# A change to a kernel

A Trainium2 kernel in raw Bass. Each change is traced through the code before it is run; then its result is given, and at the end why.

## The inputs

From the reference program:

~~~python
kernel_name = 'mk_adj_ffn_d4_adj_r2_6a4dfa'
~~~

The reference program's inputs, by name, type and shape:

~~~text
x: float32 [64, 128, 128]
adj: float32 [64, 128, 128]
L0_gnn_w_se: float32 [3, 128]
L0_gnn_b_se: float32 [3]
L0_gnn_conv1_w: float32 [128, 128, 1]
L0_gnn_bn1_g: float32 [128]
L0_gnn_bn1_b: float32 [128]
L0_gnn_bn1_m: float32 [128]
L0_gnn_bn1_v: float32 [128]
L0_gnn_conv2_w: float32 [128, 128, 17]
L0_gnn_bn2_g: float32 [128]
L0_gnn_bn2_b: float32 [128]
L0_gnn_bn2_m: float32 [128]
L0_gnn_bn2_v: float32 [128]
L0_gnn_w_msg: float32 [128, 128]
L0_gnn_b_msg: float32 [128]
L0_gnn_w_ih: float32 [384, 256]
L0_gnn_b_ih: float32 [384]
L0_gnn_w_hh: float32 [384, 128]
L0_gnn_b_hh: float32 [384]
L0_ffn_Wg: float32 [128, 8]
L0_ffn_bg: float32 [8]
L0_ffn_W1: float32 [8, 128, 256]
L0_ffn_b1: float32 [8, 256]
L0_ffn_W2: float32 [8, 256, 128]
L0_ffn_b2: float32 [8, 128]
L1_gnn_W_w: float32 [128, 128]
L1_gnn_W_b: float32 [128]
L1_gnn_A: float32 [128, 128]
L1_gnn_gate_w: float32 [1, 256]
L1_gnn_gate_b: float32 [1]
L1_ffn_router_w1: float32 [128, 64]
L1_ffn_router_b1: float32 [64]
L1_ffn_router_w2: float32 [64, 6]
L1_ffn_router_b2: float32 [6]
L1_ffn_expert_w1: float32 [6, 128, 128]
L1_ffn_expert_b1: float32 [6, 128]
L1_ffn_expert_w2: float32 [6, 128, 128]
L1_ffn_expert_b2: float32 [6, 128]
L1_ffn_expert_w3: float32 [6, 128, 128]
L1_ffn_expert_b3: float32 [6, 128]
L2_gnn_Wv: float32 [128, 128]
L2_gnn_bv: float32 [128]
L2_gnn_Wk: float32 [128, 128]
L2_gnn_bk: float32 [128]
L2_gnn_Wq: float32 [128, 128]
L2_gnn_bq: float32 [128]
L2_gnn_Wo: float32 [128, 128]
L2_gnn_bo: float32 [128]
L2_ffn_Wq_pk: float32 [128, 1024]
L2_ffn_pk_keys: float32 [2, 128, 8, 64]
L2_ffn_Wq: float32 [128, 1024]
L2_ffn_keys_table: float32 [131072, 128]
L2_ffn_values_table: float32 [131072, 128]
L2_ffn_Wo: float32 [1024, 128]
L3_gnn_eps: float32 [1]
L3_gnn_W1: float32 [128, 256]
L3_gnn_b1: float32 [256]
L3_gnn_W2: float32 [256, 128]
L3_gnn_b2: float32 [128]
L3_ffn_Wr: float32 [128, 8]
L3_ffn_br: float32 [8]
L3_ffn_ln_g: float32 [8, 128]
L3_ffn_ln_b: float32 [8, 128]
L3_ffn_W1: float32 [8, 128, 512]
L3_ffn_b1: float32 [8, 512]
L3_ffn_W2: float32 [8, 512, 128]
L3_ffn_b2: float32 [8, 128]
~~~

## The kernel

This version passes the check below. Parts that the changes do not touch are left out, as marked.

~~~python
from contextlib import ExitStack
import concourse.bass as bass
from concourse import mybir
F32 = mybir.dt.float32
U32 = mybir.dt.uint32
ALU = mybir.AluOpType
ACT = mybir.ActivationFunctionType
AXX = mybir.AxisListType.X
P = 128
# ... lines 10 to 16 stand in the diff
TOPK = 16
# ... lines 18 to 30 stand in the diff
CODE_RECTS = [(0, 1, 0, 8), (1, 1, 0, 4), (2, 2, 0, 2), (4, 4, 0, 1),
              (0, 1, 8, 8), (1, 1, 4, 4), (2, 1, 2, 3), (3, 1, 2, 2), (4, 1, 1, 2), (5, 3, 1, 1), (8, 8, 0, 1)]
def pairs_of(rects):
    return [(i, j) for i0, ni, j0, nj in rects for i in range(i0, i0 + ni) for j in range(j0, j0 + nj)]
CAND = len(pairs_of(CAND_RECTS))
CAND_HALF = len([1 for i, j in pairs_of(CAND_RECTS) if (i + 1) * (j + 1) <= HALF])
CODE = 2 * NUM_KV
# ... lines 38 to 45 left out
ROWS = [("bmsg", P), ("bg", 8), ("g1b", P), ("rb2", 6), ("bv", P), ("bo", P), ("g3b2", P), ("br", 8)]
def offsets(parts):
    at, out = 0, {}
# ... lines 49 to 52 left out
class Steps:
    def __init__(self, sem, names, base):
        self.sem = sem
        self.value = {n: base + k + 1 for k, n in enumerate(names)}
    def at(self, name):
        return self.value[name]
class Group:
    def __init__(self, number, first, size):
        self.number, self.first, self.size = number, first, size
        self.tiles = range(first, first + size)
def build(nc, x_d, adj_d, table_d, wbig_d, cols_d, rows_d, b2_d, out_d):
# ... lines 64 to 66 left out
    with ExitStack() as ctx:
        def sb(name, shape, dt=F32):
            return ctx.enter_context(nc.sbuf_tensor(name, shape, dt))[:]
        w_first = woff["f0wg"][0]
        weights_in = ctx.enter_context(nc.semaphore("weights_in"))
        sems = []
        def sem(name):
            sems.append(ctx.enter_context(nc.semaphore(name)))
# ... lines 75 to 81 stand in the diff
        head_base = sb("head_base", [P, HEADS])
        ones = sb("ones", [P, P])
        rows = sb("rows", [1, rn])
        eps_col = sb("eps_col", [P, 1])
        bn_scale = sb("bn_scale", [P, 2])
# ... lines 87 to 90 left out
        def W(name, a=0, n=None):
            o, size = woff[name]
            return wbig[:, o + a:o + (size if n is None else a + n)]
        def C(name, k=0, n=1):
            return cols[:, coff[name][0] + k:coff[name][0] + k + n]
        def R(name):
            o, n = roff[name]
            return rows[:, o:o + n]
        x_bufs = [sb(f"x{k}", [P, T]) for k in range(3)]
        adj_row_buf = sb("adj_row", [P, T])
        adjT_bufs = [sb(f"adjT{k}", [P, T]) for k in range(3)]
        xn_buf = sb("xn", [P, T])
        xnT_buf = sb("xnT", [P, T])
        xq_bufs = [sb(f"xq{k}", [P, T]) for k in range(2)]
        idx_cur = sb("idx_cur", [P, GRAPHS * PER_TILE], U32)
# ... lines 106 to 111 stand in the diff
        rstd_buf = sb("rstd", [P, GRAPHS])
        tmps = sb("tmps", [P, 7 * T])
        buf = [tmps[:, k * T:(k + 1) * T] for k in range(7)]
        h1pad_buf = sb("h1pad", [P, GRAPHS, P + 2 * PAD])
        sml_buf = [sb(f"sml{k}", [P, GRAPHS, 8]) for k in range(5)]
        idx8_buf = sb("idx8", [P, GRAPHS, 8], U32)
# ... lines 118 to 121 left out
        score = sb("score", [P, GRAPHS, 2, HEADS, TOPK])
        place = sb("place", [P, GRAPHS, 2, HEADS, TOPK], U32)
        placef = place.bitcast(F32)
        cand = buf[4][:, 0:HEADS * CAND].rearrange("p (h c) -> p h c", h=HEADS)
        fscore, pos, posf, fidx = (buf[6][:, k * PER_TILE:(k + 1) * PER_TILE].rearrange("p (h k) -> p h k", h=HEADS)
                                   for k in range(4))
        pos = pos.bitcast(U32)
        wsum = sb("wsum", [P, 2 * HEADS])
        simb_flat = simb.rearrange("p a b c -> p (a b c)")
        at_look = HEADS // 2 * HALF * CAND
        look_best = simb_flat[:, 0:HEADS * HALF * CAND_HALF].rearrange("p (h k c) -> p h k c", h=HEADS, k=HALF)
        look_rest = simb_flat[:, 0:at_look].rearrange("p (h k c) -> p h k c", h=HEADS // 2, k=HALF)
        candr = simb_flat[:, at_look:at_look + HEADS * CAND].rearrange("p (h c) -> p h c", h=HEADS)
# ... lines 135 to 137 left out
        at_max = sb("at_max", [P, HEADS])
        at_sum = sb("at_sum", [P, HEADS])
        banks = [ctx.enter_context(nc.psum_tensor(f"ps{k}", [P, 512], F32))[:] for k in range(8)]
        code = banks[5][:, 0:HEADS * CAND].rearrange("p (h c) -> p h c", h=HEADS)
        setup_in = sem("setup_in")
        setup_pool = sem("setup_pool")
        x_in = [sem(f"x_in{k}") for k in range(3)]
        adj_in = sem("adj_in")
        x_out = sem("x_out")
        dve_chain = sem("dve_chain")
# ... lines 148 to 153 stand in the diff
            for e, names in (("pe", pe), ("act", act), ("dve", dve)):
                key = f"{stage}_{e}"
                if key not in stage_sems:
                    stage_sems[key], stage_counts[key] = sem(key), 0
                out.append(Steps(stage_sems[key], names, stage_counts[key]))
                stage_counts[key] += len(names)
            return tuple(out)
        LN_P, LN_A, LN_D = ["xnT"], ["std", "xnT"], ["var", "xn"]
        def blocks_of(experts, blocks):
            return [(e, b) for e in range(experts) for b in range(blocks)]
        def moe_steps(stage, route_pe, route_act, route_dve, experts, blocks, layers):
            ks = blocks_of(experts, blocks)
# ... lines 166 to 173 left out
        def pe_order(ks):
            out = []
            for n in range(len(ks) + 1):
                if n < len(ks):
                    out.append(("h", *ks[n]))
                if n >= 1:
                    out.append(("acc", *ks[n - 1]))
            return out
        def pe_order_3layers(experts):
            out = []
            for n in range(experts + 2):
                if n < experts:
                    out.append(("h1", n))
                if 1 <= n <= experts:
                    out.append(("h2", n - 1))
                if n >= 2:
                    out.append(("acc", n - 2, 0))
            return out
        def act_order_3layers(experts):
            out = []
            for n in range(experts + 1):
                if n < experts:
                    out.append(("act1", n))
                if n >= 1:
                    out.append(("act", n - 1, 0))
# ... lines 199 to 204 left out
        def x_of(e, experts):
            return ("x", e) if e < experts - 1 else "x"
        lookup = [steps("lookup", [], ["w"], ["gap", "idx"]) for _ in range(B)]
        attend = [steps("attend", ["q0", "q1", "k0", "k1", "s0", "s1", "pT0", "pT1", "o0", "o1", "y"],
# ... lines 209 to 214 stand in the diff
            return adjT_bufs[gr.number % 3][:, 0:gr.size * P]
        def xq_of_group(gr):
            return xq_bufs[gr.number % 2][:, 0:gr.size * P]
        def v4(ap):
# ... lines 219 to 221 left out
        class Chain:
            def __init__(self, eng, s):
                self.eng, self.sem, self.n = eng, s, 0
# ... lines 225 to 230 left out
        def chunk(ap, k, n=P):
            return ap[:, k * n:(k + 1) * n]
        def lookup_slot(ap, t):
            return chunk(ap, t % GRAPHS, PER_TILE)
        def group_of(t):
            return next(gr for gr in groups if t in gr.tiles)
        def weights_act(act, t):
            Pe, A, D = lookup[t]
# ... lines 239 to 244 stand in the diff
                ins = nc.vector.tensor_tensor(dst[:, :, o:o + ni * nj].rearrange("p h (i j) -> p h i j", i=ni),
                                              a[:, :, i:i + ni].unsqueeze(3).to_broadcast([P, HEADS, ni, nj]),
                                              c[:, :, j:j + nj].unsqueeze(2).to_broadcast([P, HEADS, ni, nj]),
                                              ALU.add)
                o += ni * nj
            return ins
        def lookup_dve(dve, ch, fill, t, between=lambda s: None):
            Pe, A, D = lookup[t]
            g = t - group_of(t).first
# ... lines 254 to 256 left out
            nc.vector.tensor_tensor(code, code, C("rank", 0, CAND).unsqueeze(1).to_broadcast([P, HEADS, CAND]),
                                    ALU.add)
            for h in range(HEADS):
                ins = nc.vector.max(fscore[:, h, 0:8], cand[:, h, :])
            ch.link(ins)
            for h in range(HEADS):
                ins = nc.vector.match_replace(candr[:, h, :], fscore[:, h, 0:8], cand[:, h, :], LOW)
            ch.link(ins)
            for h in range(HEADS):
# ... lines 266 to 268 left out
            if t >= GRAPHS:
                dve.wait_ge(sums_done, (t - GRAPHS + 1) * PER_TILE)
            nc.vector.tensor_tensor(lookup_slot(wgt_cur, t).rearrange("p (h k) -> p h k", h=HEADS), fscore,
                                    fscore[:, :, 0:1].to_broadcast([P, HEADS, TOPK]), ALU.subtract)\
                .then_inc(D.sem, 1)
            between(0)
            for h in range(HEADS):
# ... lines 276 to 279 left out
            ch.link(nc.vector.tensor_scalar(posf, pos, float(CODE), None, ALU.mult))
            everyone, first, second = slice(0, HEADS), slice(0, HEADS // 2), slice(HEADS // 2, HEADS)
            for s, (hs, ks, look, n) in enumerate(((everyone, slice(0, HALF), look_best, CAND_HALF),
                                                   (first, slice(HALF, TOPK), look_rest, CAND),
                                                   (second, slice(HALF, TOPK), look_rest, CAND))):
# ... lines 285 to 302 left out
        def numbers_dve(dve, ch, g):
            nc.vector.tensor_copy(placef[:, g, 0], place[:, g, 0])
            ch.link(nc.vector.tensor_scalar(placef[:, g, 1], place[:, g, 1], float(NUM_KEYS), None, ALU.mult))
        def stages_of(gr):
# ... lines 307 to 323 left out
            F1 = moe_steps("l1ffn", ["rh", "gate"], ["rh", "exp", "exp2"], ["max", "gap"], 6, 1, 3)
# ... lines 325 to 327 left out
            G2 = steps("l2gnn", [*LN_P, "v", "q", "k", "s", "pT", "oT", "y"], [*LN_A, "v", "q", "k", "exp", "pT", "oT"],
                       [*LN_D, "s", "p", "x"])
            turns = [(g, p) for g in range(GRAPHS) for p in range(2)]
            PK = steps("search", [*LN_P, *[n for b in turns for n in (("q", *b), ("sim", *b, 0), ("sim", *b, 1))]],
                       [*LN_A, *[n for b in turns for n in (("q", *b), ("sim", *b))]],
                       [*LN_D, *[("top", *b) for b in turns]])
            G3 = steps("l3gnn", [*LN_P, "agg", "h0", "h1", "y"], [*LN_A, "h0", "h1"], [*LN_D, "h", "x"])
# ... lines 335 to 366 left out
            def l0gnn_pe(pe):
                Pe, A, D = G0
                pe.wait_ge(adj_in, 16 * (gr.number + 1))
# ... lines 370 to 397 left out
                mm(ps[4], chunk(W("whh"), 2), xnT, True, True).then_inc(Pe.sem, 1)
# ... lines 399 to 438 left out
            def l0gnn_dve(dve, ch, fill):
                Pe, A, D = G0
                dve.wait_ge(x_in[gr.number % 3], 16 * (gr.number // 3 + 1))
# ... lines 442 to 449 left out
                nc.vector.tensor_tensor(tmp[1], tmp[1], adjT, ALU.mult).then_inc(D.sem, 1)
# ... lines 451 to 455 left out
                nc.vector.tensor_tensor(tmp[6], ps[2], tmp[6], ALU.add).then_inc(D.sem, 1)
# ... lines 457 to 460 left out
                nc.vector.tensor_tensor(tmp[4], tmp[4], tmp[6], ALU.add).then_inc(D.sem, 1)
                fill(4)
                dve.wait_ge(Pe.sem, Pe.at("o"))
                nc.vector.tensor_tensor(x, x, ps[3], ALU.add).then_inc(D.sem, 1)
# ... lines 465 to 481 left out
            def bias_pe(pe, S, which, experts):
                Pe, A, D = S
                for g in range(GRAPHS):
                    ins = mm(tok(ps[4], g), tok(expert_wT[0:experts, :], g), b2[0:experts, which * P:(which + 1) * P],
                             True, True)
                ins.then_inc(Pe.sem, 1)
            def acc_pe(pe, S, e, b, blocks, hidden, w2, experts):
# ... lines 489 to 492 left out
                for g in range(GRAPHS):
                    ins = mm(tok(ps[2 + e % 2], g), tok(hidden, g), w2, b == 0 and g == 0, b == blocks - 1)
                ins.then_inc(Pe.sem, 1)
            def experts_pe(pe, S, experts, blocks, w1, w2, hidden, rhs):
                Pe, A, D = S
                ks = blocks_of(experts, blocks)
                for kind, e, b in pe_order(ks):
                    n = ks.index((e, b))
                    if kind == "h":
                        if n >= 2:
                            pe.wait_ge(A.sem, A.at(("act", *ks[n - 2])))
                        if rhs is not None and b == 0:
                            pe.wait_ge(D.sem, D.at(("xe", e)))
                        mm(ps[n % 2], chunk(w1, n), xnT if rhs is None else rhs[e % 2], True, True)\
                            .then_inc(Pe.sem, 1)
                    else:
                        acc_pe(pe, S, e, b, blocks, hidden[n % 3], chunk(w2, n), experts)
            def experts_act(act, S, experts, blocks, bias, hidden, some=None):
                Pe, A, D = S
                ks = blocks_of(experts, blocks)
                for n, (e, b) in enumerate(ks):
                    if some is not None and e not in some:
                        continue
                    act.wait_ge(Pe.sem, Pe.at(("h", e, b)))
# ... lines 517 to 522 stand in the diff
                    dve.wait_ge(Pe.sem, Pe.at("b"))
                    nc.vector.tensor_tensor(x, x, ps[4], ALU.add).then_inc(D.sem, 1)
                dve.wait_ge(Pe.sem, Pe.at(("acc", e, blocks - 1)))
                dve.wait_ge(D.sem, D.at(x_of(e - 1, experts)) if e else D.at("b"))
                for g in range(GRAPHS):
                    ins = nc.vector.scalar_tensor_tensor(tok(x, g), tok(ps[2 + e % 2], g), sml[4][:, g, e:e + 1],
                                                         tok(x, g), ALU.mult, ALU.add)
                ins.then_inc(D.sem, 1)
                if xe is not None and e + 2 < experts:
                    expert_in_dve(dve, S, e + 2, blocks, xe, xT)
            def expert_in_dve(dve, S, e, blocks, xe, xT):
                Pe, A, D = S
                if e >= 2:
                    dve.wait_ge(Pe.sem, Pe.at(("h", e - 2, blocks - 1)))
                nc.vector.tensor_scalar(xe[e % 2], xT, C("lng", e), C("lnb", e), ALU.mult, ALU.add)\
# ... lines 538 to 559 left out
            def l0ffn_act(act, ch, late):
# ... lines 561 to 564 left out
                if late is not None:
                    weights_act(act, late)
            def l0ffn_dve(dve, ch, fill, late):
# ... lines 568 to 573 left out
                nc.vector.tensor_tensor(sml[4], sml[2], sml[3], ALU.add).then_inc(D.sem, 1)
                if late is not None:
# ... lines 576 to 580 left out
                    lookup_dve(dve, ch, fill, late, experts_step)
                    weights_dve(dve, ch, late)
# ... lines 583 to 586 left out
            def l1ffn_pe(pe):
# ... lines 588 to 595 left out
                for item in pe_order_3layers(6):
                    e = item[1]
                    if item[0] == "h1":
                        if e >= 1:
                            pe.wait_ge(A.sem, A.at(("act1", e - 1)))
                        mm(ps[0], chunk(W("f1w1"), e), xnT, True, True).then_inc(Pe.sem, 1)
                    elif item[0] == "h2":
# ... lines 603 to 605 left out
                        mm(ps[1], chunk(W("f1w2"), e), tmp[2 + e % 2], True, True).then_inc(Pe.sem, 1)
                    else:
                        acc_pe(pe, F1, e, 0, 1, tmp[e % 2], chunk(W("f1w3"), e), 6)
            def l1ffn_act(act, ch, late):
# ... lines 610 to 619 left out
                wT_act(act, F1)
                for item in act_order_3layers(6):
                    e = item[1]
                    if item[0] == "act1":
                        act.wait_ge(Pe.sem, Pe.at(("h1", e)))
# ... lines 625 to 635 stand in the diff
                Pe, A, D = S
                lg = bank[:, 0:GRAPHS * n].rearrange("p (g e) -> p g e", g=GRAPHS)
                nc.vector.memset(sml[0], -1.0)
                ch.link(nc.vector.tensor_reduce(col4[0], lg, AXX, ALU.max))
                nc.vector.tensor_tensor(sml[1][:, :, 0:n], lg, col4[0].unsqueeze(2).to_broadcast([P, GRAPHS, n]),
                                        ALU.subtract).then_inc(D.sem, 1)
                dve.wait_ge(A.sem, A.at(("route", "exp")))
                ch.link(nc.vector.tensor_reduce(col4[1], sml[1][:, :, 0:n], AXX, ALU.add))
                ch.link(nc.vector.reciprocal(col4[2], col4[1]))
                ch.link(nc.vector.tensor_tensor(sml[0][:, :, 0:n], sml[1][:, :, 0:n],
                                                col4[2].unsqueeze(2).to_broadcast([P, GRAPHS, n]), ALU.mult))
            def l1ffn_dve(dve, ch, fill, late):
# ... lines 648 to 655 left out
                ch.link(nc.vector.tensor_scalar(col4[2], col4[1], 1.0, None, ALU.add))
                ch.link(nc.vector.reciprocal(col4[3], col4[2]))
                ch.link(nc.vector.tensor_tensor(col4[1], col4[1], col4[3], ALU.mult))
                nc.vector.tensor_tensor(sml[2], sml[2], b8(col4[3]), ALU.mult)
                ch.link(nc.vector.tensor_tensor(sml[3], sml[3], b8(col4[1]), ALU.mult))
                nc.vector.tensor_tensor(sml[4], sml[2], sml[3], ALU.add).then_inc(D.sem, 1)
                if late is not None:
# ... lines 663 to 667 left out
                    lookup_dve(dve, ch, fill, late, experts_step)
                    weights_dve(dve, ch, late)
# ... lines 670 to 700 left out
            def l3route_dve(dve, ch, fill):
# ... lines 702 to 727 left out
                nc.vector.tensor_tensor(sml[4], sml[2], sml[3], ALU.add).then_inc(D.sem, 1)
# ... lines 729 to 777 left out
            def l1gnn_dve(dve, ch, fill):
# ... lines 779 to 802 left out
                nc.vector.tensor_reduce(col4[2], v4(tmp[4]), AXX, ALU.add).then_inc(D.sem, 1)
# ... lines 804 to 810 left out
                nc.vector.tensor_tensor(x, x, tmp[6], ALU.add).then_inc(D.sem, 1)
# ... lines 812 to 858 left out
            def l2gnn_dve(dve, ch, fill):
# ... lines 860 to 865 left out
                ch.link(nc.vector.tensor_tensor(tmp[5], ps[4], adj_row, ALU.mult))
                ch.link(nc.vector.tensor_tensor(tmp[5], tmp[5], tmp[6], ALU.add))
# ... lines 868 to 871 left out
                nc.vector.tensor_tensor(v4(tmp[3]), v4(tmp[3]), col4[2].unsqueeze(2).to_broadcast([P, GRAPHS, P]),
                                        ALU.mult).then_inc(D.sem, 1)
                fill(14)
                dve.wait_ge(Pe.sem, Pe.at("y"))
                nc.vector.scalar_tensor_tensor(x, ps[3], 0.0, x, ALU.max, ALU.add).then_inc(D.sem, 1)
                dve.wait_ge(D.sem, D.at("x"))
            def search_pe(pe):
# ... lines 879 to 881 left out
                for n, (g, p) in enumerate(turns):
                    if n >= 2:
                        pe.wait_ge(A.sem, A.at(("q", *turns[n - 2])))
                    for hp in range(4):
                        ins = mm(chunk(banks[n % 2], hp), chunk(W("pkq"), 4 * p + hp), tok(xq, g), True, True)
# ... lines 887 to 890 left out
                    for hp in range(4):
                        for hh in range(2):
                            part = slice(hh * DK, (hh + 1) * DK)
                            ins = mm(chunk(banks[2 + hh], hp), chunk(buf[n % 2], hp)[part, :],
                                     chunk(W("keys"), 4 * p + hp)[part, :], True, True)
                            if hp == 3:
                                ins.then_inc(Pe.sem, 1)
            def search_act(act, ch, at_once=()):
# ... lines 899 to 901 left out
                for n, (g, p) in enumerate(turns):
# ... lines 903 to 906 left out
                    if p == 0 and g - 1 in at_once:
                        t = gr.first + g - 1
                        weights_act(act, t)
                        act.wait_ge(lookup[t][2].sem, lookup[t][2].at("idx"))
                    for hh in range(2):
                        act.wait_ge(Pe.sem, Pe.at(("sim", g, p, hh)))
# ... lines 913 to 918 stand in the diff
                fill(8)
                for n, (g, p) in enumerate(turns):
                    dve.wait_ge(A.sem, A.at(("sim", g, p)))
                    units = [(hh * 4 + hp, hp * 2 + hh) for hp in range(4) for hh in range(2)]
# ... lines 923 to 941 left out
                    if p == 1:
                        dve.wait_ge(D.sem, D.at(("top", g, p)))
                        found(g)
            def l3gnn_pe(pe):
# ... lines 946 to 951 left out
                for b in range(2):
                    mm(ps[2 + b], chunk(W("g3w1"), b), tmp[0], True, True).then_inc(Pe.sem, 1)
                bias_row(ps[4], R("g3b2"), P)
                pe.wait_ge(A.sem, A.at("h1"))
                for g in range(GRAPHS):
                    for b in range(2):
                        ins = mm(tok(ps[4], g), tok(tmp[1 + b], g), chunk(W("g3w2"), b), False,
# ... lines 959 to 967 left out
            def l3gnn_dve(dve, ch, fill):
# ... lines 969 to 973 left out
                nc.vector.scalar_tensor_tensor(tmp[0], xnT, eps1[:, 0:1], ps[1], ALU.mult, ALU.add)\
# ... lines 975 to 977 left out
                nc.vector.tensor_tensor(x, x, ps[4], ALU.add).then_inc(D.sem, 1)
                dve.wait_ge(D.sem, D.at("x"))
            pe = dict(l0gnn=l0gnn_pe, l0ffn=l0ffn_pe, l1gnn=l1gnn_pe, l1ffn=l1ffn_pe, l2gnn=l2gnn_pe, search=search_pe,
                      l3gnn=l3gnn_pe, l3route=l3route_pe, l3experts=l3experts_pe)
            act = dict(l0gnn=l0gnn_act, l0ffn=l0ffn_act, l1gnn=l1gnn_act, l1ffn=l1ffn_act, l2gnn=l2gnn_act,
                       search=search_act, l3gnn=l3gnn_act, l3route=l3route_act, l3experts=l3experts_act)
            dve = dict(l0gnn=l0gnn_dve, l0ffn=l0ffn_dve, l1gnn=l1gnn_dve, l1ffn=l1ffn_dve, l2gnn=l2gnn_dve,
                       search=search_dve, l3gnn=l3gnn_dve, l3route=l3route_dve, l3expert=l3expert_dve)
            ends = dict(l0gnn=(G0[2], "x"), l0ffn=(F0[2], "x"), l1gnn=(G1[2], "x"), l1ffn=(F1[2], "x"),
                        l2gnn=(G2[2], "x"), search=(PK[2], ("top", *turns[-1])), l3gnn=(G3[2], "x"), l3experts=(F3[2], "x"),
                        adj=(G2[2], "s"))
            return pe, act, dve, ends
        def row_of(n):
# ... lines 991 to 1023 stand in the diff
        def attend_pe(pe, t, before):
            Pe, A, D = attend[t]
            gr = group_of(t)
            xq = tok(xq_of_group(gr), t - gr.first)
            for steps_before, last in before:
                pe.wait_ge(steps_before.sem, steps_before.at(last))
            for f in range(2):
                q, k, _ = at_bank[f]
                for j in range(4):
                    ins = mm(chunk(banks[q], j), chunk(W("wq"), 4 * f + j), xq, True, True)
                ins.then_inc(Pe.sem, 1)
            pe.wait_ge(sums_done, (t + 1) * PER_TILE)
            for f in range(2):
                for j in range(4):
                    ins = nc.tensor.transpose(chunk(banks[at_bank[f][1]], j), kv[:, t % 2, 4 * f + j, 0:P], ident)
                ins.then_inc(Pe.sem, 1)
            for f in range(2):
                q, k, _ = at_buf[f]
                pe.wait_ge(A.sem, A.at(f"k{f}"))
                for j in range(4):
                    ins = mm(chunk(banks[at_bank[f][2]], j), chunk(q, j), chunk(k, j), True, True)
                ins.then_inc(Pe.sem, 1)
            for f in range(2):
                pe.wait_ge(D.sem, D.at(f"p{f}"))
                for j in range(4):
                    ins = nc.tensor.transpose(chunk(banks[at_bank[f][0]], j), chunk(at_buf[f][2], j), ident)
                ins.then_inc(Pe.sem, 1)
            for f in range(2):
                pe.wait_ge(A.sem, A.at(f"pT{f}"))
                for j in range(4):
                    ins = mm(chunk(banks[at_bank[f][1]], j), kv[:, t % 2, 4 * f + j, P:2 * P], chunk(at_buf[f][0], j),
                             True, True)
                ins.then_inc(Pe.sem, 1)
            for f in range(2):
                pe.wait_ge(A.sem, A.at(f"o{f}"))
                for j in range(4):
                    h = 4 * f + j
                    ins = mm(banks[6][:, 0:P], chunk(at_buf[f][1], j), chunk(W("wo"), h), h == 0, h == HEADS - 1)
# ... lines 1062 to 1084 left out
        def attend_dve(dve, ch, t, fill):
            Pe, A, D = attend[t]
            gr = group_of(t)
# ... lines 1088 to 1105 left out
            nc.vector.tensor_tensor(x, x, banks[6][:, 0:P], ALU.add).then_inc(D.sem, 1)
            dve.wait_ge(D.sem, D.at("x"))
        dve_links = []
        with nc.Block() as block:
            @block.sync
            def _(sp):
                sp.dma_start(cols, cols_d).then_inc(setup_in, 16)
                sp.dma_start(rows, rows_d).then_inc(setup_in, 16)
                sp.dma_start(b2, b2_d).then_inc(setup_in, 16)
                sp.dma_start(wbig[:, 0:w_first], wbig_d[:, 0:w_first]).then_inc(setup_in, 16)
                sp.wait_ge(setup_in, 64)
            @block.gpsimd
            def _(pool):
# ... lines 1119 to 1126 left out
                pool.iota(head_base, [[1, HEADS]], base=0, channel_multiplier=0,
# ... lines 1128 to 1132 left out
            def _(dve):
# ... lines 1134 to 1136 left out
                ch.link(nc.vector.tensor_scalar(head_base, head_base, float(NUM_KV), None, ALU.mult))
                ch.link(nc.vector.tensor_scalar(eps1, C("g3eps"), 1.0, None, ALU.add))
                nc.vector.tensor_scalar(bse_m2, C("bse"), -2.0, None, ALU.mult)
                nc.vector.tensor_tensor(gru_bias, C("bih", 0, 2), C("bhh", 0, 2), ALU.add)
                dve.wait_ge(act_chain, 1)
                ch.link(nc.vector.reciprocal(bn_scale, bn_scale))
                for k, name in enumerate(("bn1", "bn2")):
                    s, d = bn_scale[:, k:k + 1], bn_shift[:, k:k + 1]
                    ch.link(nc.vector.tensor_tensor(s, s, C(name, 0), ALU.mult))
                    ch.link(nc.vector.tensor_tensor(d, s, C(name, 2), ALU.mult))
                    ch.link(nc.vector.tensor_tensor(d, C(name, 1), d, ALU.subtract))
                dve_links.append(ch.n)
            @block.scalar
            def _(act):
# ... lines 1151 to 1155 left out
        ENGINES = [stages_of(gr) for gr in groups]
        PE_OF, ACT_OF, DVE_OF, END_OF = ([e[k] for e in ENGINES] for k in range(4))
        PASSES = len(groups) + 2
        def pass_of(p):
            cur = groups[p] if p < len(groups) else None
            mid = groups[p - 1] if 1 <= p <= len(groups) else None
            old = groups[p - 2] if p >= 2 else None
            turns = [("attend", t) for t in mid.tiles[:-1]] if mid else []
            late = list(mid.tiles[2:]) if mid else []
            def turn(k):
                return turns[k:k + 1]
            out = []
            out += [("l0gnn", cur)] if cur else []
# ... lines 1169 to 1184 stand in the diff
            kind, what = step[:2]
            if kind == "attend":
                return [(attend[what][2], "x")]
            if kind == "late":
                return [(lookup[what][2], "idx")]
            if kind == "early":
                out = [(lookup[what.tiles[:2][-1]][2], "idx")]
# ... lines 1192 to 1197 stand in the diff
            def _(sp):
                for p in range(PASSES):
                    if p < len(groups):
                        gr = groups[p]
                        here = slice(gr.first, gr.first + gr.size)
                        sp.dma_start(v4(x_of_group(gr)), x_d[here].rearrange("g n d -> n g d"))\
                            .then_inc(x_in[p % 3], 16)
                        if p >= 1:
                            last, name = END_OF[p - 1]["adj"]
                            sp.wait_ge(last.sem, last.at(name))
                        sp.dma_start(v4(adj_row_buf[:, 0:gr.size * P]), adj_d[here].rearrange("g n m -> n g m"))\
# ... lines 1209 to 1214 stand in the diff
                        last, name = END_OF[p - 2]["l3experts"]
                        sp.wait_ge(last.sem, last.at(name))
                        sp.dma_start(out_d[here].rearrange("g n d -> n g d"), v4(x_of_group(gr))).then_inc(x_out, 16)
                        sp.wait_ge(x_out, 16 * (p - 1))
            @block.gpsimd
            def _(pool):
                gather_pool(pool)
            @block.tensor
            def _(pe):
                for n, step in enumerate(order):
                    kind, what = step[:2]
                    if kind == "l0ffn" and what.number == 0:
                        pe.wait_ge(weights_in, 16)
                    if kind == "attend":
                        attend_pe(pe, what, end_of(order[n - 1]))
                    elif kind == "early":
                        if step[2]:
                            PE_OF[step[2].number]["l3experts"](pe)
                    elif kind != "late":
                        PE_OF[what.number][kind](pe)
            @block.scalar
# ... lines 1236 to 1244 stand in the diff
                    elif kind == "early":
                        if step[2]:
                            ACT_OF[step[2].number]["l3experts"](act)
                        for t in what.tiles[:2]:
                            weights_act(act, t)
                    elif kind in ("l0ffn", "l1ffn"):
# ... lines 1251 to 1273 stand in the diff
                    if kind == "attend":
                        sums((what + 1) * PER_TILE)
# ... lines 1276 to 1286 stand in the diff
                        def experts_step(s):
                            if left:
                                fill(1)
                                expert(dve, left.pop(0))
                        for t in what.tiles[:2]:
                            lookup_dve(dve, ch, fill, t, experts_step)
                        while left:
                            experts_step(0)
                        for t in what.tiles[:2]:
# ... lines 1296 to 1313 stand in the diff
                            DVE_OF[what.number]["l3expert"](dve, e)
                    else:
                        DVE_OF[what.number][kind](dve, ch, fill)
        nc.all_engine_barrier()
def kernel(**inputs):
# ... lines 1319 to 1327 left out
    flat = {pair: n for n, pair in enumerate(pairs_of(CAND_RECTS))}
    rank = np.array([[CODE * flat[pair] for pair in pairs_of(CODE_RECTS)]], np.float32)
    wih = a["L0_gnn_w_ih"].T
    parts = dict(
# ... lines 1332 to 1339 left out
        wq=a["L2_ffn_Wq"], wo=a["L2_ffn_Wo"].reshape(HEADS, P, P).transpose(1, 0, 2).reshape(P, -1),
        g3w1=a["L3_gnn_W1"], g3w2=rows_first(a["L3_gnn_W2"][None]), f3wr=a["L3_ffn_Wr"],
        f3w1=a["L3_ffn_W1"].transpose(1, 0, 2).reshape(P, -1), f3w2=rows_first(a["L3_ffn_W2"]))
    wbig = np.concatenate([parts[n] for n, _ in WEIGHTS], 1)
# ... lines 1344 to 1354 left out
    cols = np.concatenate([colp[n] for n, _ in COLS], 1)
    rowp = dict(bmsg=a["L0_gnn_b_msg"], bg=a["L0_ffn_bg"], g1b=a["L1_gnn_W_b"], rb2=a["L1_ffn_router_b2"],
                bv=a["L2_gnn_bv"], bo=a["L2_gnn_bo"], g3b2=a["L3_gnn_b2"], br=a["L3_ffn_br"])
    rows = np.concatenate([rowp[n] for n, _ in ROWS])[None]
    b2 = np.concatenate([a["L0_ffn_b2"], pad(a["L1_ffn_expert_b3"], 8), a["L3_ffn_b2"]], 1)
# ... lines 1360 to 1362 left out
    for name, arr in (("x", a["x"]), ("adj", a["adj"]), ("table", table), ("wbig", wbig), ("cols", cols),
# ... lines 1364 to 1366 left out
        args.append(nc.dram_tensor(f"in_{name}_dram", arr.shape, mybir.dt.from_np(arr.dtype),
                                   kind="ExternalInput").ap())
    args.append(nc.dram_tensor("out_0_dram", a["x"].shape, F32, kind="ExternalOutput").ap())
# ... lines 1370 to 1372 left out
~~~

## The check

Each version is built for the chip and then run in the instruction-level simulator with its race detector on. The run must end, and the outputs must be finite and agree with the reference within bounds. A version can fail by a data race, a semaphore race, a deadlock, NaN or inf, wrong values, a read of memory that it has not written, or a refusal by the build. The simulator fills memory that was never written with NaN and refuses most reads of bytes that still belong to an earlier tile. The race detector takes semaphore waits and drains, with what follows from them, as order. Queue order serves between TensorE's matmuls and transposes, except in the row-tile case below; on another engine it does not order a compute instruction's write after an earlier compute instruction's read, whatever the distance. It also counts as data races, when nothing orders them, two engines on one PSUM bank and 32-partition quadrant, reads included; two matmuls from different row tiles of one tiling mode into one bank and quadrant; and two Pool instructions in which different Q7 cores both read or both write the same 16 partitions, the cores being counted from each operand's start partition. A wait on an engine's compute instruction covers its earlier compute instructions. Most reads of SBUF or PSUM bytes last written under another tensor's name are refused, padding included.

## Change 1, to the kernel above

~~~diff
--- before.py
+++ after.py
@@ -10,7 +10,7 @@
 B = 64
 GRAPHS = 4
 T = GRAPHS * P
-SIZES = [GRAPHS] * (B // GRAPHS)
+SIZES = [GRAPHS] * 15 + [3, 1]
 TAPS = 17
 PAD = TAPS // 2
 HEADS = 8
@@ -18,13 +18,16 @@
 NUM_KEYS = 128
 NUM_KV = NUM_KEYS ** 2
 DK = 64
-RING = 24
+RING = 18
 PER_TILE = HEADS * TOPK
+BY_SYNC = 2
+BY_ACT = 1
+BY_POOL = PER_TILE - BY_SYNC - BY_ACT
+LOADS = 8
 NEG = 9.0e15
 LOW = -3.0e38
 PACE = 0.84
-BEFORE_EARLY = 100
-AT_ONCE = (0, 1)
+RESERVE = 84
 EPS = 1e-5
 HALF = TOPK // 2
 CAND_RECTS = [(0, 1, 0, 16), (1, 1, 0, 8), (2, 1, 0, 5), (3, 1, 0, 4), (4, 1, 0, 3), (5, 3, 0, 2), (8, 8, 0, 1)]
@@ -75,7 +78,9 @@
             return sems[-1]
         wbig = sb("wbig", [P, wn])
         cols = sb("cols", [P, cn])
-        b2 = sb("b2", [8, 3 * P])
+        b2_all = sb("b2_all", [P, 3 * P])
+        b2 = b2_all[0:8, :]
+        row_numbers = b2_all[32:33, 0:(BY_SYNC + BY_ACT) * P].bitcast(U32)
         ident = sb("ident", [P, P])
         causal = sb("causal", [P, P])
         iota8 = sb("iota8", [P, 8])
@@ -106,6 +111,7 @@
         wgt_cur = sb("wgt_cur", [P, GRAPHS * PER_TILE])
         ring = sb("ring", [P, RING, 2 * P])
         kv = sb("kv", [P, 2, HEADS, 2 * P])
+        sync_rows = sb("sync_rows", [P, 2, BY_SYNC + BY_ACT, 2 * P])
         bn_st_buf = sb("bn_st", [P, GRAPHS, 6])
         bn_mv_buf = sb("bn_mv", [P, GRAPHS, 2])
         std_buf = sb("std", [P, GRAPHS])
@@ -148,6 +154,10 @@
         act_chain = sem("act_chain")
         ring_full = [sem(f"ring_full{k}") for k in range(RING)]
         sums_done = sem("sums_done")
+        numbers_in = sem("numbers_in")
+        rows_full = [sem(f"rows_full{k}") for k in range(8)]
+        act_numbers_in = sem("act_numbers_in")
+        act_rows_full = [sem(f"act_rows_full{k}") for k in range(8)]
         stage_sems, stage_counts = {}, {}
         def steps(stage, pe, act, dve):
             out = []
@@ -209,6 +219,8 @@
                         ["q0", "q1", "k0", "k1", "e0", "e1", "pT0", "pT1", "o0", "o1"],
                         ["s0", "s1", "p0", "p1", "x"]) for _ in range(B)]
         groups = [Group(n, sum(SIZES[:n]), size) for n, size in enumerate(SIZES)]
+        def at_once(gr):
+            return range(min(2, gr.size)) if gr.number == 0 or gr.size < GRAPHS else range(0)
         def x_of_group(gr):
             return x_bufs[gr.number % 3][:, 0:gr.size * P]
         def adjT_of_group(gr):
@@ -239,6 +251,7 @@
             act.wait_ge(D.sem, D.at("gap"))
             w = lookup_slot(wgt_cur, t)
             nc.scalar.activation(w, w, ACT.Exp).then_inc(A.sem, 1)
+            rows_of_act[0].looked(t)
         def sums_of_pairs(dst, rects, a, c):
             o = 0
             for i, ni, j, nj in rects:
@@ -517,6 +530,8 @@
                     if n >= 3:
                         act.wait_ge(Pe.sem, Pe.at(("acc", *ks[n - 3])))
                     nc.scalar.activation(hidden[n % 3], ps[n % 2], ACT.Gelu, bias=C(bias, n)).then_inc(A.sem, 1)
+                    if blocks == 2 or n % 2:
+                        rows_of_act[0].some(1)
             def expert_dve(dve, S, e, experts, blocks, x, xe=None, xT=None):
                 Pe, A, D = S
                 if e == 0:
@@ -625,11 +640,13 @@
                         if e >= 2:
                             act.wait_ge(Pe.sem, Pe.at(("h2", e - 2)))
                         nc.scalar.activation(tmp[2 + e % 2], ps[0], ACT.Relu, bias=C("f1b1", e)).then_inc(A.sem, 1)
+                        rows_of_act[0].some(1)
                     else:
                         act.wait_ge(Pe.sem, Pe.at(("h2", e)))
                         if e >= 2:
                             act.wait_ge(Pe.sem, Pe.at(("acc", e - 2, 0)))
                         nc.scalar.activation(tmp[e % 2], ps[1], ACT.Relu, bias=C("f1b2", e)).then_inc(A.sem, 1)
+                        rows_of_act[0].some(2)
                 if late is not None:
                     weights_act(act, late)
             def softmax6_dve(dve, ch, S, n, bank):
@@ -913,6 +930,9 @@
                         ins = nc.scalar.copy(simb[:, n % 2, 4 * hh:4 * hh + 4, :],
                                              banks[2 + hh].rearrange("p (u k) -> p u k", u=4))
                     ins.then_inc(A.sem, 1)
+                    rows_of_act[0].some(3 if n == 0 else 2)
+                if GRAPHS - 1 in at_once:
+                    weights_act(act, gr.first + GRAPHS - 1)
             def search_dve(dve, ch, fill, found=lambda g: None):
                 Pe, A, D = PK
                 ln_dve(dve, ch, PK, x, xn, fill)
@@ -991,33 +1011,103 @@
             pair, r = n % PER_TILE // (2 * TOPK), n % (2 * TOPK)
             return n // PER_TILE, r // 2, 2 * pair + r % 2, r % 2
         def gather_pool(pool):
-            for n in range(B * PER_TILE):
-                t, k, h, half = row_of(n)
-                if n % PER_TILE == 0:
-                    pool.wait_ge(lookup[t][2].sem, lookup[t][2].at("idx"))
-                if n >= RING:
-                    pool.wait_ge(sums_done, n - RING + 1)
+            for t in range(B):
+                pool.wait_ge(lookup[t][2].sem, lookup[t][2].at("idx"))
+                for r in range(BY_POOL):
+                    g, (_, k, h, half) = t * BY_POOL + r, row_of(r)
+                    if g >= RING:
+                        before = g - RING
+                        pool.wait_ge(sums_done, before // BY_POOL * PER_TILE + before % BY_POOL + 1)
+                    c = h * TOPK + k
+                    pool.indirect_dma_start(ring[:, g % RING, :], None, table_d,
+                                            bass.IndirectOffsetOnAxis(lookup_slot(idx_cur, t)[:, c:c + 1], 0))\
+                        .then_inc(ring_full[g % RING], 16)
+        def rows_sync(sp, t):
+            sp.wait_ge(lookup[t][2].sem, lookup[t][2].at("idx"))
+            for j in range(BY_SYNC):
+                _, k, h, half = row_of(BY_POOL + j)
                 c = h * TOPK + k
-                pool.indirect_dma_start(ring[:, n % RING, :], None, table_d,
-                                        bass.IndirectOffsetOnAxis(lookup_slot(idx_cur, t)[:, c:c + 1], 0))\
-                    .then_inc(ring_full[n % RING], 16)
+                sp.dma_start(chunk(row_numbers, j), lookup_slot(idx_cur, t)[:, c:c + 1]).then_inc(numbers_in, 16)
+            sp.wait_ge(numbers_in, 16 * BY_SYNC * (t + 1))
+            if t >= 2:
+                sp.wait_ge(sums_done, (t - 1) * PER_TILE)
+            for j in range(BY_SYNC):
+                for p0 in range(0, P, LOADS):
+                    _, rows = nc.values_load_multi_w_load_instructions(
+                        chunk(row_numbers, j)[:, p0:p0 + LOADS], engines=[mybir.EngineType.SP], min_val=0,
+                        max_val=HEADS * NUM_KV - 1, skip_runtime_bounds_check_because=
+                        "a lookup's number is a pair of key numbers under 128 each and a head number")
+                    for p, row in enumerate(rows):
+                        sp.dma_start(sync_rows[p0 + p:p0 + p + 1, t % 2, j, :], table_d[bass.ds(row, 1), :])\
+                            .then_inc(rows_full[t % 8], 16)
+        class RowsOfAct:
+            def __init__(self, act):
+                self.act, self.tiles, self.at, self.numbers = act, [], 0, False
+            def looked(self, t):
+                self.tiles.append(t)
+            def ask(self):
+                t = self.tiles[0]
+                _, k, h, half = row_of(PER_TILE - 1)
+                c = h * TOPK + k
+                self.act.wait_ge(lookup[t][2].sem, lookup[t][2].at("idx"))
+                self.act.dma_start(chunk(row_numbers, BY_SYNC), lookup_slot(idx_cur, t)[:, c:c + 1])\
+                    .then_inc(act_numbers_in, 16)
+                self.numbers = True
+            def fetch(self):
+                t = self.tiles[0]
+                if self.at == 0:
+                    self.act.wait_ge(act_numbers_in, 16 * (t + 1))
+                    if t >= 2:
+                        self.act.wait_ge(sums_done, (t - 1) * PER_TILE)
+                _, rows = nc.values_load_multi_w_load_instructions(
+                    chunk(row_numbers, BY_SYNC)[:, self.at:self.at + LOADS], engines=[mybir.EngineType.Activation],
+                    min_val=0, max_val=HEADS * NUM_KV - 1, skip_runtime_bounds_check_because=
+                    "a lookup's number is a pair of key numbers under 128 each and a head number")
+                for p, row in enumerate(rows):
+                    self.act.dma_start(sync_rows[self.at + p:self.at + p + 1, t % 2, BY_SYNC, :],
+                                       table_d[bass.ds(row, 1), :]).then_inc(act_rows_full[t % 8], 16)
+                self.at += LOADS
+                if self.at == P:
+                    self.tiles.pop(0)
+                    self.at, self.numbers = 0, False
+            def some(self, n):
+                for _ in range(n):
+                    if self.tiles:
+                        if self.numbers:
+                            self.fetch()
+                        else:
+                            self.ask()
+            def all_of(self, t):
+                while t in self.tiles:
+                    self.some(1)
+        rows_of_act = []
         def sum_dve(dve, n):
             t, k, h, half = row_of(n)
             c = h * TOPK + k
             w = lookup_slot(wgt_cur, t)[:, c:c + 1]
+            r = n % PER_TILE
+            if r < BY_POOL:
+                g = t * BY_POOL + r
+                row = ring[:, g % RING, :]
+                dve.wait_ge(ring_full[g % RING], 16 * (g // RING + 1))
+            else:
+                row = sync_rows[:, t % 2, r - BY_POOL, :]
+                if r < BY_POOL + BY_SYNC:
+                    dve.wait_ge(rows_full[t % 8], 16 * P * BY_SYNC * (t // 8 + 1))
+                else:
+                    dve.wait_ge(act_rows_full[t % 8], 16 * P * (t // 8 + 1))
             acc, out = chunk(banks[7], half, 2 * P), kv[:, t % 2, h, :]
-            dve.wait_ge(ring_full[n % RING], 16 * (n // RING + 1))
             if n >= 2:
                 dve.wait_ge(sums_done, n - 1)
             if k == 0:
-                nc.vector.tensor_scalar(acc, ring[:, n % RING, :], w, None, ALU.mult).then_inc(sums_done, 1)
+                nc.vector.tensor_scalar(acc, row, w, None, ALU.mult).then_inc(sums_done, 1)
             elif k < TOPK - 1:
-                nc.vector.scalar_tensor_tensor(acc, ring[:, n % RING, :], w, acc, ALU.mult, ALU.add)\
+                nc.vector.scalar_tensor_tensor(acc, row, w, acc, ALU.mult, ALU.add)\
                     .then_inc(sums_done, 1)
             else:
                 if t >= 2:
                     dve.wait_ge(attend[t - 2][0].sem, attend[t - 2][0].at("o1"))
-                nc.vector.scalar_tensor_tensor(out, ring[:, n % RING, :], w, acc, ALU.mult, ALU.add)\
+                nc.vector.scalar_tensor_tensor(out, row, w, acc, ALU.mult, ALU.add)\
                     .then_inc(sums_done, 1)
         at_buf = [(at_q, at_k, at_s), (buf[0], buf[1], buf[2])]
         at_bank = [(5, 6, 5), (1, 2, 1)]
@@ -1169,16 +1259,21 @@
             out += [("attend", old.tiles[-1])] if old else []
             out += [("l0ffn", cur, late[0] if late else None)] if cur else [("late", t) for t in late]
             out += [("l1gnn", cur)] if cur else []
-            out += [("l1ffn", cur, late[1] if late[1:] else None)] if cur else []
             out += turn(0)
-            out += [("l2gnn", cur)] if cur else []
-            out += [("l3gnn", old)] if old else []
-            out += turn(1)
-            out += [("search", cur)] if cur else []
+            out += [("l1ffn", cur, late[1] if late[1:] else None), ("l2gnn", cur)] if cur else []
+            if cur and at_once(cur):
+                out += [("search", cur)] + turn(1)
+                out += [("l3gnn", old)] if old else []
+            else:
+                out += [("l3gnn", old)] if old else []
+                out += turn(1)
+                out += [("search", cur)] if cur else []
             out += turn(2)
             out += [("l3route", old)] if old else []
-            out += [("early", cur, old)] if old and cur else [("l3experts", old)] if old else []
-            out += [("early", cur, None)] if cur and mid and not old else []
+            if cur and not at_once(cur):
+                out += [("early", cur, old)]
+            elif old:
+                out += [("l3experts", old)]
             return out
         order = [step for p in range(PASSES) for step in pass_of(p)]
         def end_of(step):
@@ -1192,6 +1287,9 @@
                 return out + ([END_OF[step[2].number]["l3experts"]] if step[2] else [])
             if kind == "l3route":
                 return []
+            if kind == "search" and at_once(what):
+                g = at_once(what)[-1]
+                return [END_OF[what.number][kind], (lookup[what.first + g][2], "idx")]
             return [END_OF[what.number][kind]]
         with nc.Block() as block:
             @block.sync
@@ -1209,6 +1307,9 @@
                             .then_inc(adj_in, 16)
                     if p == 0:
                         sp.dma_start(wbig[:, w_first:], wbig_d[:, w_first:]).then_inc(weights_in, 16)
+                    if 1 <= p <= len(groups):
+                        for t in groups[p - 1].tiles:
+                            rows_sync(sp, t)
                     if p >= 2:
                         gr = groups[p - 2]
                         here = slice(gr.first, gr.first + gr.size)
@@ -1236,9 +1337,11 @@
             def _(act):
                 ch = Chain(act, act_chain)
                 ch.n = 1
+                rows_of_act.append(RowsOfAct(act))
                 for step in order:
                     kind, what = step[:2]
                     if kind == "attend":
+                        rows_of_act[0].all_of(what)
                         attend_act(act, what)
                     elif kind == "late":
                         weights_act(act, what)
@@ -1251,23 +1354,24 @@
                         ACT_OF[what.number][kind](act, ch, step[2])
                     elif kind == "l3experts":
                         ACT_OF[what.number][kind](act)
-                    elif kind == "search" and what.number == 0:
-                        ACT_OF[0][kind](act, ch, AT_ONCE)
+                    elif kind == "search":
+                        ACT_OF[what.number][kind](act, ch, at_once(what))
                     else:
                         ACT_OF[what.number][kind](act, ch)
             @block.vector
             def _(dve):
                 ch = Chain(dve, dve_chain)
                 ch.n = dve_links[0]
-                due, done, looked, attended = [0.0], [0], [0], [0]
+                due, done, looked, attended, started = [0.0], [0], [0], [0], [0]
                 def bound():
-                    return min(looked[0] * PER_TILE, (attended[0] + 2) * PER_TILE)
+                    return min(looked[0] * PER_TILE, (attended[0] + 2) * PER_TILE + 2 * (TOPK - 1))
                 def sums(upto):
                     while done[0] < min(bound(), upto):
                         sum_dve(dve, done[0])
                         done[0] += 1
                 def fill(n):
-                    due[0] = max(min(due[0] + n * PACE, bound()), done[0])
+                    soon = started[0] * PER_TILE - (RESERVE if started[0] < B else 0)
+                    due[0] = max(min(due[0] + n * PACE, bound(), soon), done[0])
                     sums(int(due[0]))
                 for step in order:
                     kind, what = step[:2]
@@ -1276,11 +1380,12 @@
                         attend_dve(dve, ch, what, fill)
                         attended[0] += 1
                     elif kind == "late":
+                        started[0] += 1
                         lookup_dve(dve, ch, fill, what)
                         weights_dve(dve, ch, what)
                         looked[0] += 1
                     elif kind == "early":
-                        due[0] = max(min(due[0], what.first * PER_TILE - BEFORE_EARLY), done[0])
+                        started[0] += len(what.tiles[:2])
                         numbers_dve(dve, ch, slice(0, what.size))
                         expert = DVE_OF[step[2].number]["l3expert"] if step[2] else None
                         left = list(range(8)) if step[2] else []
@@ -1296,18 +1401,21 @@
                             weights_dve(dve, ch, t)
                             looked[0] += 1
                     elif kind in ("l0ffn", "l1ffn"):
+                        started[0] += step[2] is not None
                         DVE_OF[what.number][kind](dve, ch, fill, step[2])
                         looked[0] += step[2] is not None
-                    elif kind == "search" and what.number == 0:
+                    elif kind == "search":
+                        now = at_once(what)
                         def found(g):
-                            if g in AT_ONCE:
+                            if g in now:
+                                started[0] += 1
                                 numbers_dve(dve, ch, slice(g, g + 1))
                                 lookup_dve(dve, ch, fill, what.first + g)
                                 weights_dve(dve, ch, what.first + g)
                                 looked[0] += 1
-                            elif g == GRAPHS - 1:
-                                numbers_dve(dve, ch, slice(len(AT_ONCE), GRAPHS))
-                        DVE_OF[0][kind](dve, ch, fill, found)
+                            elif now and g == what.size - 1:
+                                numbers_dve(dve, ch, slice(len(now), what.size))
+                        DVE_OF[what.number][kind](dve, ch, fill, found)
                     elif kind == "l3experts":
                         for e in range(8):
                             fill(6.8)
~~~

### Trace

**Step 1. Hunks in order.**
- SIZES becomes fifteen groups of 4, then 3 and 1. RING goes 24 to 18. BY_SYNC=2, BY_ACT=1, BY_POOL=125, LOADS=8, RESERVE=84 are new; AT_ONCE and BEFORE_EARLY go.
- `b2` becomes partitions 0:8 of `b2_all`; `row_numbers` is partition 32 of it, viewed as U32.
- `sync_rows` [P,2,3,256] is new.
- 18 semaphores are added and 6 ring semaphores dropped.
- `at_once(gr)` is a function.
- ACT gets `looked`/`some` calls in `weights_act`, `experts_act`, l1ffn and search.
- Pool gathers 125 rows a tile, SP 2, ACT 1; `sum_dve` picks the source.
- `pass_of` moves turn(0) before l1ffn, and search before turn(1) for at-once groups; `end_of` follows.
- SP calls `rows_sync`; DVE's `bound`, `fill` and `started` change.

**Step 2. Sizes and space.** 15*4+3+1 = 64 = B. Ring shrinks by 6*1024 = 6144 bytes a partition; `sync_rows` adds 2*3*256*4 = 6144. `b2_all` keeps 1536 bytes a partition. Net growth is zero. Semaphores grow by 12 net; the printed ones stay well under 256.

**Step 3. `row_numbers`.** Three chunks of 128 words fill [1,384] exactly. Does the setup load of `b2` overlap it? That load covers partitions 0:8, this is partition 32. Each chunk is written by a DMA from `idx_cur` and waited on (`numbers_in`, 32*(t+1); `act_numbers_in`, 16*(t+1)) before the register loads. At t=0 the values are 32 and 16; at t=63, 2048 and 1024. A [P,1] column feeds a [1,P] row, 128 elements on both sides; whether the builder insists on equal shapes is not printed.

**Step 4. Rewriting `row_numbers` for the next tile.** SP's loads of tile t read the chunk; SP then issues tile t+1's DMA into it. No semaphore stands between them. Each load's value is used by the row DMAs that precede the next tile's DMA in SP's stream, so the sequencer has had the value before it can issue that DMA. How the detector records a register load is not shown; this stays a moderate risk. ACT's `ask` has the same form.

**Step 5. Pool ring.** At t=0, r=18: g=18, before=0, waits `sums_done` >= 1, the first sum. At g=125 (t=1,r=0): before=107, waits 108. At g=143 (t=1, r=18): before=125, so 1*128+0+1 = 129, tile 1's first sum. Correct. DVE waits `16*(g//18+1)` on slot g%18; each slot has one DMA in flight.

**Step 6. `sync_rows` and counts.** Slot t%2 is rewritten after `sums_done >= (t-1)*PER_TILE`, meaning tile t-2 is summed. `rows_full[t%8]` gains 2*128*16 = 4096 a tile; the wait for t=63 is 32768. ACT's peak is 16384. The next use of a semaphore is 8 tiles later, behind the sums wait, so increments do not mix. The Trainium skill does not give a semaphore's maximum value; the eight-way split keeps this under 65536.
Row index r: 125, 126 go to SP slots 0, 1; 127 to slot 2. `row_of(BY_POOL + j)` and `row_of(PER_TILE - 1)` agree with `sum_dve`.

**Step 7. The `+ 2 * (TOPK - 1)` bound.** It lets 30 sums of tile attended+2 start. Those are r=0..29, k=0..14, heads 0 and 1, writing only bank 7. r=30 has k=15 and would write `kv` after a wait on "o1"; it stays out. Closed.

**Step 8. Tails of the groups.** Size 1: `at_once` is range(1); the loop never meets g=1, so `if GRAPHS - 1 in at_once` issues weights for tile 63. This assumes GRAPHS inside `stages_of` is the group size, set in omitted lines (`turns` and `ps` uses fit that). Size 3: weights at g=1 and g=2; tile 62 is late in pass 16. `found`: group 15 at g=2 converts slice(2,3); group 16 uses g=0 in `now`. Slots t%4 are 0,1,2 and 3.
Passes 0..18 cover every attend: 60 and 61 in pass 16, 62 in 17, 63 in 18.

**Step 9. Can `lookup_dve` wait for sums DVE has not issued?** It waits `(t-3)*128`. Early tiles 4, 5 need tiles 0, 1: attended in that pass. In pass 15, lookup 60 needs tile 56: attended at turn(0). Lookup 61 needs 58*128, while attend 57 now comes after the search. The 128 sums of tile 57 must come from fills, among them those in attend 56, l1ffn with lookup 59, l2gnn, search and lookup 60. At PACE 0.84 that asks about 153 units. The caps allow it: attended=57 gives 59*128+30, looked is at least 59, `soon` at least 60*128-84. Printed units are only 14 and 8; the rest are omitted. Since a full pass must carry about 512 sums, these stages probably reach it, but the page does not prove it. Lookup 63 needs tile 59, attended at the start of pass 16.

**Step 10. ACT waits on sums.** Each tile takes 17 `some` units. With f the first tile of the middle group: l0ffn serves f, whose wait is tile f-2; attend f finishes it. l1ffn gives 6+12 = 18: f+1 complete, f+2 asked. Search gives 3+7*2 = 17: f+2 fetched after tile f's sums, f+3 asked. l3experts serves f+3 after tile f+1's sums. Each needed sum is issued by an earlier attend. `all_of` covers remainders.

**Step 11. DVE waiting on SP or ACT rows too soon?** Before early, `soon` holds tile f-1 to r<44; within early `looked` moves only after `while left`. So the experts that SP's output wait needs are issued first. In pass 15, tile 60's rows r=125 and 126 come after output of group 13. DVE would need 253 sums past attend 58's requirement before its last expert; the printed eight 6.8 units give about 46. Omitted fills leave some room, yet reaching that needs a large lead. Pass 16 with tile 63 is alike.

**Step 12. Other moved neighbours.** `xq_bufs` parity: search 15 writes buffer 1, attend 57 reads buffer 0. Attend 57 uses bank 5 after the lookup's `code`; `end_of` adds that lookup's "idx". The `sml` and aliases of `at_q` are in omitted lines.

**Step 13. Weighing.** No certain fault was traced. The likeliest failures are a deadlock through fill pacing (lookup 61, or rows demanded early), then a detector report on `row_numbers`. The riskiest new access is the reuse of `sync_rows`, closed by `sp.wait_ge(sums_done, (t - 1) * PER_TILE)` and its ACT twin. A pass is forecast.

Verdict before the run: it passes the check (chance of passing: 64 in 100).

### Result

The version deadlocked.

~~~text
DeadlockException: Deadlock detected!
simulate(): machine quiescent with 16 timeline(s) still parked — deadlock:
  core 0 I-117838: parked on SemWait { wait: SyncWait { sync_type: semaphore, id: 128, ant_name: Some("sums_done"), wait_mode: sem_ge_imm, wait_value: Some(129), wait_reg: None }, receive_overhead_ns: 8 }
  core 0 I-149860: parked on SemWait { wait: SyncWait { sync_type: semaphore, id: 155, ant_name: Some("l0gnn_dve"), wait_mode: sem_ge_imm, wait_value: Some(11), wait_reg: None }, receive_overhead_ns: 12 }
  core 0 I-166408: parked on SemWait { wait: SyncWait { sync_type: semaphore, id: 153, ant_name: Some("l0gnn_pe"), wait_mode: sem_ge_imm, wait_value: Some(23), wait_reg: None }, receive_overhead_ns: 8 }
  core 0 I-232791: parked on SemWait { wait: SyncWait { sync_type: semaphore, id: 139, ant_name: Some("act_rows_full0"), wait_mode: sem_ge_imm, wait_value: Some(2048), wait_reg: None }, receive_overhead_ns: 11 }
[cut]
~~~

## Trying a fix

The vector queue stands at tile 0's last row: `act_rows_full0` >= 2048 is 16 * P. The pool's `sums_done` >= 129 is its tile 1, r=18. The two l0gnn waits are likely group 1's. In search of group 0, ACT meets tile 0 at n=2; six calls of `some(2)` give one `ask` and 11 of 16 fetches. Its next units are in l0ffn, behind l0gnn. Yet `soon` = 2 * 128 - 84 = 172 lets `fill` issue sum 127 in l0gnn, so DVE and ACT wait for each other. Tile 3 repeats this: five fetches remain when l0gnn of group 2 begins. `fill` must stop at BY_POOL until ACT issued the tile's rows in an earlier step and SP's pass allows them. Draining tiles 0 and 1 alone misses the rest. Lookup 61's sums need forcing.

~~~diff
--- before.py
+++ after.py
@@ -1044,4 +1044,5 @@
             def __init__(self, act):
                 self.act, self.tiles, self.at, self.numbers = act, [], 0, False
+                self.step, self.ended = 0, []
             def looked(self, t):
                 self.tiles.append(t)
@@ -1070,4 +1071,5 @@
                 if self.at == P:
                     self.tiles.pop(0)
+                    self.ended.append(self.step)
                     self.at, self.numbers = 0, False
             def some(self, n):
@@ -1339,5 +1341,6 @@
                 ch.n = 1
                 rows_of_act.append(RowsOfAct(act))
-                for step in order:
+                for number, step in enumerate(order):
+                    rows_of_act[0].step = number
                     kind, what = step[:2]
                     if kind == "attend":
@@ -1364,4 +1367,5 @@
                 ch.n = dve_links[0]
                 due, done, looked, attended, started = [0.0], [0], [0], [0], [0]
+                by_pass, fetched = [0], [0]
                 def bound():
                     return min(looked[0] * PER_TILE, (attended[0] + 2) * PER_TILE + 2 * (TOPK - 1))
@@ -1372,8 +1376,12 @@
                 def fill(n):
                     soon = started[0] * PER_TILE - (RESERVE if started[0] < B else 0)
-                    due[0] = max(min(due[0] + n * PACE, bound(), soon), done[0])
+                    whole = max(min(by_pass[0], fetched[0]), done[0] // PER_TILE)
+                    due[0] = max(min(due[0] + n * PACE, bound(), soon, whole * PER_TILE + BY_POOL), done[0])
                     sums(int(due[0]))
-                for step in order:
+                for number, step in enumerate(order):
                     kind, what = step[:2]
+                    if kind == "l0gnn":
+                        by_pass[0] = what.first
+                    fetched[0] = len([s for s in rows_of_act[0].ended if s < number])
                     if kind == "attend":
                         sums((what + 1) * PER_TILE)
@@ -1410,4 +1418,5 @@
                             if g in now:
                                 started[0] += 1
+                                sums((what.first + g - GRAPHS + 1) * PER_TILE)
                                 numbers_dve(dve, ch, slice(g, g + 1))
                                 lookup_dve(dve, ch, fill, what.first + g)
~~~

Paced sums now stop at r=125 until ACT issued that tile's rows in an earlier step; only attend and lookup 61 force further, and ACT should have issued those rows by then. No memory or semaphore is added. The cap lowers the lead, and the forced sums supply what lookup 61 waits for. Remaining risks are unit counts in omitted lines, the scalar block being traced before the vector block, and a race on rewriting `row_numbers` that the deadlock may have hidden. Chance of passing: 66 in 100.

The patched version passed the check.

The run confirms that the cap cures the deadlock; the patched version was not run on a chip. ACT keeps its rows, and the DVE gives up part of its lead. "Tile 3 repeats this: five fetches remain" guesses at left-out lines: it needs l0ffn's block count. "Lookup 61's sums need forcing" is not shown either: the patch was never tried without the forced `sums`. It was not tried without `by_pass` either.

## Why change 1 failed

The rule is in the code: an in-order stream must not wait for work that its partner issues only after waiting for something that this stream issues later. Before the change Pool fetched every row and waited only for a tile's "idx" and for earlier sums, so a sum needed ACT for its tile's weights but for no row. A chip would hang too: the Trainium skill's page "Debugging Trainium Hangs" lists unsatisfiable semaphore waits as a cause (not run).

The trace in hindsight. Step 11 asked the right question but only of `early` and SP's output wait: "`soon` holds tile f-1 to r<44; within early". In pass 1's `l0gnn` the same cap is tile 1, r<44, so all of tile 0 is open. Within `early` it also missed that `started` rises before the experts: `looked` then leaves all of tile f-1 open, while by step 10 ACT fetches that tile's rows among the same experts. Whether the left-out fills get that far is not shown.

Step 10 checked ACT's waits on sums, not the DVE's waits on ACT's rows. It also wrote "l0ffn serves f" without noting that `l0gnn`, which calls `fill(4)`, precedes it. Its "`all_of` covers remainders" fails for the same reason: `all_of` runs only at an `attend` step, and pass 1's first one comes after `l0gnn`. Counting pass 0's search against the 17 units of a tile would have shown the open path; the exact fills are not printed, but nothing printed stops it.

Step 13 ranked deadlock first among risks, through "lookup 61, or rows demanded early", but step 11 had tied the second to `early` and output waits, not to this cycle, and the forecast of a pass was wrong. The patched version forces the sums for lookup 61, so its pass does not settle whether step 9's pacing would have sufficed. It keeps both forms of step 4's `row_numbers` reuse, SP's and ACT's, and passes.

To carry over. When an in-order engine gets background fetches spread over its stages, count the units it has issued before each stage and compare them with the furthest consumer wait the pacing cap allows there, first pass included.
